# A change to a kernel

A Trainium2 kernel in Tile for eight cores. Each change is traced through the code before it is run; then its result is given, and at the end why.

## The inputs

From the reference program:

~~~python
kernel_name = 'mk_conv_attn_hybrid_d2_conv_nchw256_52d0c3'
~~~

The reference program's inputs, by name, type and shape, before any split over the cores:

~~~text
x: bfloat16 [1, 256, 48, 48]
L0_conv_Wq: bfloat16 [256, 256]
L0_conv_bq: bfloat16 [256]
L0_conv_Wk: bfloat16 [256, 256]
L0_conv_bk: bfloat16 [256]
L0_conv_Wv: bfloat16 [256, 256]
L0_conv_bv: bfloat16 [256]
L0_conv_Wo: bfloat16 [256, 256]
L0_conv_bo: bfloat16 [256]
L1_attn_W0: bfloat16 [256, 256]
L1_attn_b0: bfloat16 [256]
L1_attn_Ws: bfloat16 [256, 64]
L1_attn_bs: bfloat16 [64]
L1_attn_Wqkv: bfloat16 [256, 768]
L1_attn_bqkv: bfloat16 [768]
L1_attn_Wout: bfloat16 [256, 256]
L1_attn_bout: bfloat16 [256]
L1_ffn_Wg: bfloat16 [256, 8]
L1_ffn_bg: bfloat16 [8]
L1_ffn_W1: bfloat16 [8, 256, 1024]
L1_ffn_b1: bfloat16 [8, 1024]
L1_ffn_W2: bfloat16 [8, 1024, 256]
L1_ffn_b2: bfloat16 [8, 256]
~~~

## The kernel

This version passes the check below. Parts that the changes do not touch are left out, as marked.

~~~python
import concourse.bass as bass
import concourse.tile as tile
from concourse import mybir
from concourse.masks import make_identity
ACT = mybir.ActivationFunctionType
ALU = mybir.AluOpType
AX = mybir.AxisListType
F32 = mybir.dt.float32
BF = mybir.dt.bfloat16
I32 = mybir.dt.int32
U32 = mybir.dt.uint32
PSUM = bass.MemoryType.PSUM
GROUPS = [list(range(8))]
NPX = 2304
CAP = 128
LIMIT = 2.0 * (8.0 * 60.0) ** 2 / 1.05
T = 288
NQ = 1152
TT = 96
# ... lines 20 to 25 left out
def kernel(tc, ins, outs):
    nc = tc.nc
    X = ins["x"].rearrange("a c h w -> (a c) (h w)")
    OUT = outs[0].rearrange("a c h w -> (a c) (h w)")
    w = {k: ins[k][:] for k in ins}
    def vec(name):
        return w[name].rearrange("(a n) -> a n", a=1)
    with tc.tile_pool(name="const", bufs=1) as cp, tc.tile_pool(name="work", bufs=1) as wk, tc.tile_pool(name="psT", bufs=1, space=PSUM) as pt:
        def pj(shape, dt=F32):
            return pt.tile(shape, dt, name="pj", tag="pj")
# ... lines 36 to 40 left out
        nc.scalar.dma_start(out=rows_e[2:6, :].rearrange("p (d n) -> p d n", d=2), in_=w["L0_conv_bq"].rearrange("(a b n) -> a b n", b=1, n=64).broadcast_to([4, 2, 64]))
        bvb = cp.tile([128, 256], BF, name="bvb")
        nc.scalar.dma_start(out=bvb[:], in_=vec("L0_conv_bv").broadcast_to([128, 256]))
        nhalf = cp.tile([128, 3, 1], F32, name="nhalf")
        nc.vector.memset(nhalf[:], -0.5)
        xs = cp.tile([128, 2, NPX], BF, name="xs")
        for off, n, a in XCH:
            nc.sync.dma_start(out=xs[:, :, off:off + n], in_=X[:, off:off + n].rearrange("(k p) n -> p k n", p=128))
        wz = cp.tile([128, 512], BF, name="wz")
        nc.vector.memset(wz[:], 0.0)
        idb = cp.tile([128, 128], BF, name="idb")
        make_identity(nc, idb[:])
# ... lines 53 to 56 left out
        def load2(name, n, eng):
            t = cp.tile([128, 2, n], BF, name="ld_" + name)
            eng.dma_start(out=t[:], in_=w[name].rearrange("(k p) n -> p k n", p=128))
# ... lines 60 to 67 left out
        xc = cp.tile([128, 2, 2 * SH + T], BF, name="xc")
        nc.sync.dma_start(out=xc[:, :, 0:SH], in_=X[:, bass.ds(pid * SH + SH, SH)].rearrange("(k p) n -> p k n", p=128))
        nc.sync.dma_start(out=xc[:, :, 2 * SH:2 * SH + T], in_=X[:, bass.ds(pid * T, T)].rearrange("(k p) n -> p k n", p=128))
        nc.sync.dma_start(out=xc[:, :, SH:2 * SH], in_=X[:, 0:SH].rearrange("(k p) n -> p k n", p=128))
# ... lines 72 to 77 stand in the diff
        def vview(t, i):
            return t[:, i, 256:516].rearrange("p (h d) -> p h d", h=4)
        for t in (kvo, kvs):
            for i in range(2):
                nc.gpsimd.memset(vview(t, i)[:, :, 64:65], 1.0)
        wo_n = load2("L0_conv_Wo", 256, nc.sync)
        w0_n = load2("L1_attn_W0", 256, nc.sync)
# ... lines 85 to 87 left out
        wg_n = load2("L1_ffn_Wg", 8, nc.sync)
# ... lines 89 to 91 left out
        def loadrow(name, n):
            t = cp.tile([1, n], BF, name="row_" + name)
            nc.sync.dma_start(out=t[:], in_=vec(name))
            return t
        bo_r = loadrow("L0_conv_bo", 256)
# ... lines 97 to 103 stand in the diff
        w2 = cp.tile([128, 8, 8, 256], BF, name="w2")
        junk = wk.tile([128, 512], BF, name="junk")
        stc = wk.tile([128, 4], F32, name="stc")
        aacc = [wk.tile([128, 2], F32, name="aacc%d" % c) for c in range(len(XCH) - 1)] + [stc[:, 2:4]]
# ... lines 108 to 112 left out
        for c, (off, n, a) in enumerate(XCH):
            nc.scalar.activation(junk[:, 0:a], xs[:, 1, off:off + a], ACT.Copy, scale=1.0 / NPX, accum_out=aacc[c][:, 0:1])
            nc.scalar.activation(junk[:, 0:a], xs[:, 1, off:off + a], ACT.Square, scale=1.0 / 48.0, accum_out=aacc[c][:, 1:2])
            m = (n + 511) // 512
            for j in range(m):
                nc.vector.bn_stats(b0st[:, blk, :], xs[:, 0, off + j * (n // m):off + (j + 1) * (n // m)])
                blk += 1
            nc.vector.bn_stats(b1st[:, c, :], xs[:, 1, off + a:off + n])
        for d, b in ((stc, b0st), (st1, b1st)):
            nc.vector.bn_aggr(d[:, 0:2], b[:])
            nc.vector.scalar_tensor_tensor(d[:, 1:2], d[:, 0:1], d[:, 0:1], d[:, 1:2], ALU.mult, ALU.add)
        xn = cp.tile([128, 2, 2 * SH + T], BF, name="xn")
# ... lines 125 to 127 left out
        wkT = cp.tile([128, 2, 256], BF, name="wkT")
        wvT = cp.tile([128, 2, 256], BF, name="wvT")
        woT = cp.tile([128, 2, 256], BF, name="woT")
        w0T = cp.tile([128, 2, 256], BF, name="w0T")
# ... lines 132 to 138 stand in the diff
        bq2r = cp.tile([1, 768], BF, name="bq2r")
        woutm = cp.tile([128, 2, 4, 256], BF, name="woutm")
        mask4 = cp.tile([128, 4, 64], BF, name="mask4")
        osb = wk.tile([128, QT, 64], BF, name="osb")
        sel0 = cp.tile([8, 128], BF, name="sel0")
        iot = cp.tile([TT, 3, 8], F32, name="iot")
        cap = cp.tile([TT, CAP], BF, name="cap")
        ut = cp.tile([TT, TT], BF, name="ut")
        idw = cp.tile([TT, 3, TT + 8], BF, name="idw")
        idf = cp.tile([128, 128], F32, name="idf")
        with tc.tile_pool(name="psA", bufs=2, space=PSUM) as pa, tc.tile_pool(name="pexp", bufs=7) as pe:
            def big(shape=(128, 2, 512), dt=F32):
                return pa.tile(list(shape), dt, name="s", tag="s")
            def warm(n, ps, rhs):
                for _ in range(n):
                    nc.tensor.matmul(ps[:, 0, 0:rhs.shape[-1]], wz[:, 0:128], rhs, start=True, stop=True)
            def transpose_w(dst, src, eng, ps):
                for co in range(2):
                    for ci in range(2):
                        nc.tensor.transpose(ps[:, ci, co * 128:(co + 1) * 128], src[:, co, ci * 128:(ci + 1) * 128], idb[:])
                eng(dst[:], ps[:])
            op = pa.tile([128, 3, 512], F32, name="o", tag="o", bufs=1)
            wps = big()
            warm(13, wps, wz[:])
            warm(4, wps, xs[:, 0, XCH[2][0]:XCH[2][0] + 512])
            ps = pj([128, 6])
            nc.tensor.matmul(ps[:], rows_e[:], idb[:6, :6], start=True, stop=True)
# ... lines 166 to 168 left out
            for c in range(len(XCH) - 1):
                nc.tensor.matmul(gps[:, 2:4], gmf, aacc[c][:], start=c == 0, stop=False, skip_group_check=True)
            nc.tensor.matmul(gps, gmf, stc[:], start=False, stop=False, skip_group_check=True)
            nc.tensor.matmul(gps[:, 2:4], gmb[:], st1[:], start=False, stop=True, skip_group_check=True)
# ... lines 173 to 175 left out
            nc.vector.tensor_tensor(ve[:], gs[:, :, 0:1], gs[:, :, 0:1], ALU.mult)
            nc.vector.scalar_tensor_tensor(ve[:], gs[:, :, 1:2], 1e-5, ve[:], ALU.add, ALU.subtract)
# ... lines 178 to 219 left out
            with tc.collective(replica_groups=GROUPS, shared_outs=kvg, sems=2) as cc:
                incs = [cc.remote_dma_broadcast_einops(kvg[i], kvo[:, i, :], remote_sem=cc.sems[i], repeat="R p f -> S p R f") for i in range(2)]
                for i in range(2):
                    cc.wait_inc(cc.sems[i], incs[i], acquire=[kvg[i]])
# ... lines 224 to 263 left out
            work = {}
            def wo_T():
# ... lines 266 to 269 left out
                for co in range(2):
                    for m in range(2):
                        nc.tensor.transpose(ps[:, m, co * 128:(co + 1) * 128], wop[:, co, m * 128:(m + 1) * 128], idb[:])
                nc.vector.tensor_copy(woT[:], ps[:])
            ksq = xs[:].rearrange("p k n -> p (k n)").rearrange("p (i n) -> p i n", n=256)
# ... lines 275 to 279 left out
            def squares():
# ... lines 281 to 283 left out
                nc.gpsimd.tensor_tensor(qsq[:], qdf, qdf, ALU.mult)
                nc.gpsimd.tensor_tensor(ksq[:, 0:2], kvs[:, :, 0:256], kvs[:, :, 0:256], ALU.mult)
                for a in range(2):
                    nc.gpsimd.tensor_tensor(ksq[:, 2 + 8 * a:10 + 8 * a], kvg[a][:, :, 0:256], kvg[a][:, :, 0:256], ALU.mult)
            def norms(part):
                if part == 0:
                    nps.append(pj([128, 128]))
                    for t in range(QT):
                        nc.tensor.matmul(nps[0][:, 72 + t:73 + t], qsq[:, t * 128:(t + 1) * 128], ones[:, 0:1], start=True, stop=True)
# ... lines 293 to 295 left out
                if part == 2:
                    nc.vector.tensor_reduce(nrm[:, 0:1], nps[0][:, 0:72], AX.X, ALU.max)
                    nc.vector.tensor_reduce(nrm[:, 1:2], nps[0][:, 72:81], AX.X, ALU.max)
            def bound():
                ps = pj([1, 2, 128])
                for c in range(2):
                    nc.tensor.matmul(ps[:, c, :], nrm[:, c:c + 1], idf[:], start=True, stop=True)
                m2 = wk.tile([1, 2, 1], F32, name="m2")
                nc.vector.tensor_reduce(m2[:], ps[:], AX.X, ALU.max)
                pr = wk.tile([1, 1], F32, name="pr")
                nc.vector.tensor_tensor(pr[:], m2[:, 0, :], m2[:, 1, :], ALU.mult)
                nc.vector.tensor_single_scalar(flag[:], pr[:], LIMIT, ALU.is_le)
            def fold_s():
                ps = pj([128, 2, 64])
# ... lines 310 to 316 stand in the diff
                    nc.tensor.matmul(ps[:], b0c[:, k:k + 1], ws_n[:, k, :], start=k == 0, stop=k == 1)
                nc.vector.tensor_tensor(bws[:], ps[:], bs_r[:], ALU.add)
                ps = pj([TT, 64])
                nc.tensor.matmul(ps[:], ones[0:1, 0:TT], bws[:], start=True, stop=True)
                nc.vector.tensor_copy(bwsb[:], ps[:])
            def fold_qkv(c, m):
                ps = pj([128, 384])
                for k in range(2):
                    nc.tensor.matmul(ps[:], w0T[:, k, c * 128:(c + 1) * 128], wqkv_n[:, k, m * 384:(m + 1) * 384], start=k == 0, stop=k == 1)
                nc.vector.tensor_copy(wq2[:, c, m * 384:(m + 1) * 384], ps[:])
            def fold_bq(m):
                ps = pj([1, 384])
                for k in range(2):
                    nc.tensor.matmul(ps[:], b0c[:, k:k + 1], wqkv_n[:, k, m * 384:(m + 1) * 384], start=k == 0, stop=k == 1)
                nc.vector.tensor_tensor(bq2r[:, m * 384:(m + 1) * 384], ps[:], bqkv_r[:, m * 384:(m + 1) * 384], ALU.add)
            def late_cols():
                ps = pj([128, 66], BF)
                nc.tensor.transpose(ps[:], rows[:], idb[:66, :66])
                nc.vector.tensor_copy(cols[:], ps[:, 0:64])
                nc.vector.tensor_copy(b0c[:], ps[:, 64:66])
            def late_const():
                make_identity(nc, idf[:])
# ... lines 339 to 342 left out
                for b in range(4):
                    r = slice(b * 32, b * 32 + 32)
                    nc.gpsimd.tensor_copy(woutm[r, :, b, :], wout_n[r, :, :])
                nc.gpsimd.memset(sel0[:], 0.0)
                nc.gpsimd.memset(sel0[0:1, :], 1.0)
# ... lines 348 to 351 left out
                cap_i = cp.tile([TT, CAP], I32, name="cap_i")
                nc.gpsimd.iota(cap_i[:], pattern=[[1, CAP]], base=1, channel_multiplier=0)
                nc.gpsimd.tensor_copy(cap[:], cap_i[:])
                nc.gpsimd.memset(ut[:], 1.0)
                nc.gpsimd.affine_select(out=ut[:], in_=ut[:], compare_op=ALU.is_gt, fill=0.0, base=0, pattern=[[1, TT]], channel_multiplier=-1)
                for i in range(3):
                    nc.gpsimd.tensor_copy(idw[:, i, 0:TT], idb[0:TT, 0:TT])
            work[14] = [squares]
# ... lines 360 to 369 stand in the diff
                nc.scalar.activation(p[:], ss.pop(n)[:], ACT.Exp, scale=0.125)
                if n + 2 < NSLOT:
                    ss[n + 2] = scores(n + 2)
                pv(n, p)
                for f in work.get(n, ()):
                    f()
            safe = nc.values_load(flag[0:1, 0:1], min_val=0, max_val=1)
            with tc.If(safe < 1):
# ... lines 378 to 381 left out
                with tc.For_i(0, 18, 1) as t:
                    nc.vector.tensor_copy(kc[:], kva[:, bass.ds(t, 1), :])
                    for j in range(QT):
                        s = big()
                        for r in range(2):
                            h = slice(r * 64, r * 64 + 64)
                            nc.tensor.matmul(s[:, r, 0:256], qdf[h, j * 128:(j + 1) * 128], kc[h, 0, 0:256], start=True, stop=True)
                        nc.vector.tensor_reduce(mt[:, j, :], s[:, :, 0:256], AX.XY, ALU.max)
# ... lines 390 to 394 left out
                ps = pj([128, 128], BF)
                nc.tensor.transpose(ps[:], nm[:].rearrange("p a b -> p (a b)"), idb[:])
# ... lines 397 to 402 left out
                nc.vector.tensor_tensor(pick[:], pick[:], nmt[:].broadcast_to([128, QT, 128]), ALU.mult)
                pf = pick[:].rearrange("p t n -> p (t n)")
                nc.vector.memset(o[:], 0.0)
                with tc.For_i(0, 18, 1) as t:
                    nc.vector.tensor_copy(kc[:], kva[:, bass.ds(t, 1), :])
                    for co in range(2):
                        for c in (0, 4, 8):
                            m = min(4, QT - c)
                            q = slice(c * 128, (c + m) * 128)
                            s = big()
                            for r in range(2):
                                h = slice(r * 64, r * 64 + 64)
                                nc.tensor.matmul(s[:, r, 0:m * 128], kc[h, 0, co * 128:(co + 1) * 128], qdf[h, q], start=True, stop=False)
                                nc.tensor.matmul(s[:, r, 0:m * 128], ones[h, :], pf[h, q], start=False, stop=True)
                            p = pe.tile([128, 2, 512], BF, name="p")
                            nc.scalar.activation(p[:, :, 0:m * 128], s[:, :, 0:m * 128], ACT.Exp, scale=0.125)
                            for r in range(2):
                                v0 = 256 + (2 * co + r) * 65
                                for x in range(m):
                                    j = c + x
                                    b, y = (0, j) if j < 7 else (2, j - 7)
                                    nc.tensor.matmul(o[:, b, y * 65:y * 65 + 65], p[:, r, x * 128:(x + 1) * 128], kc[:, 0, v0:v0 + 65], start=False, stop=False, skip_group_check=True)
# ... lines 425 to 428 left out
            nc.scalar.copy(os_[:].rearrange(f), o[:, 1, 0:455])
            nc.vector.tensor_tensor(os_[:].rearrange(f), o[:, 0, 0:455], os_[:].rearrange(f), ALU.add)
            nc.vector.reciprocal(rd[:, 0:7], os_[:, :, 64:65])
# ... lines 432 to 498 stand in the diff
                sm = wk.tile([TT, 3, 1], F32, name="sm")
# ... lines 500 to 518 stand in the diff
                    nc.vector.scalar_tensor_tensor(smr[:, i, :], sm[:, i, :], -1.0, r1[:, i, :], ALU.mult, ALU.mult)
                    nc.vector.tensor_scalar(sw[:, i, :], se[:, i, :], sm[:, i, :], None, ALU.mult)
                    nc.vector.tensor_scalar(swr[:, i, :], se[:, i, :], smr[:, i, :], None, ALU.mult)
                    for c in (2, 0, 1):
                        lhsT = ones[0:TT, :] if c == 2 else x1[:, i, c * 128:(c + 1) * 128]
                        nc.tensor.matmul(zp[:, c, :], lhsT, (sw if c == 2 else swr)[:, i, :], start=i == 0 and c == 2, stop=i == 2 and c == 1, skip_group_check=True)
                zs = wk.tile([128, 192], BF, name="zs")
                vcopy(zs[:], zp[:].rearrange("p a b -> p (a b)"))
                zall = wk.tile([128, 8, 192], BF, name="zall")
                with tc.collective(replica_groups=GROUPS, shared_outs=[zall[:]], sems=1) as cc:
                    (recv,) = cc.sems
                    inc = cc.remote_dma_broadcast_einops(zall[:], zs[:], remote_sem=recv, repeat="R p f -> S p R f")
                    cc.wait_inc(recv, inc, acquire=[zall[:]])
                swT = wk.tile([64, T], BF, name="swT")
                ps = pm([64, T], BF)
# ... lines 534 to 540 stand in the diff
                for r in range(8):
                    nc.tensor.matmul(zsum[:].rearrange("p a b -> p (a b)"), idb[:], zall[:, r, 0:128], start=r == 0, stop=r == 7)
                den = wk.tile([128, 64], F32, name="den")
                nc.vector.tensor_scalar_add(den[:], dsum[:], 1e-9)
                db = wk.tile([1, 64], BF, name="db")
                scopy(db[:], dsum[0:1, :])
                zb = wk.tile([128, 2, 64], BF, name="zb")
                scopy(zb[:], zsum[:])
                rden = wk.tile([128, 1, 64], F32, name="rden")
# ... lines 550 to 564 stand in the diff
                sc = ph([128, 4, 64])
                for n in range(2):
                    nc.vector.tensor_tensor(qm[:, n], qps_[:, n:n + 1, :].broadcast_to([128, 4, 64]), mr[:], ALU.mult)
# ... lines 568 to 570 left out
                nc.vector.tensor_tensor(vT[:], vps[:], rden[:].broadcast_to([128, 2, 64]), ALU.mult)
                vw = wk.tile([128, 2, 2, 256], BF, name="vw")
                vwp = []
                for g in range(2):
                    ps = pm([128, 2, 256])
                    vwp.append(ps)
# ... lines 577 to 580 left out
                nc.vector.tensor_reduce(smx[:], sc[:], AX.X, ALU.max)
                sd = wk.tile([128, 4, 64], F32, name="sd")
                nc.vector.tensor_tensor(sd[:], sc[:], smx[:].broadcast_to([128, 4, 64]), ALU.subtract)
                scopy(vw[:, 0], vwp[0][:])
                nc.scalar.activation(sd[:], sd[:], ACT.Exp, scale=32.0 ** -0.5)
                scopy(vw[:, 1], vwp[1][:])
                nc.scalar.activation(dum[:, 1:2], sd[0:1, 0, 0:1], ACT.Gelu)
                sz = wk.tile([128, 4, 1], F32, name="sz")
                nc.vector.tensor_reduce(sz[:], sd[:], AX.X, ALU.add)
# ... lines 590 to 596 stand in the diff
                    nc.tensor.transpose(ps[:, g, :], sa[:, 2 * g:2 * g + 2, :].rearrange("p a b -> p (a b)"), idb[:])
                vcopy(aT[:], ps[:])
                mp = pm([64, 256])
                for g in range(2):
                    for n in range(2):
                        nc.tensor.matmul(mp[:], aT[:, g, n * 64:(n + 1) * 64], vw[:, g, n, :], start=g == 0 and n == 0, stop=g == 1 and n == 1)
                ms = wk.tile([64, 256], BF, name="ms")
# ... lines 604 to 637 stand in the diff
                for c in range(2):
                    nc.vector.tensor_tensor(m12[:, c], iot[:], i8f[:, :, c:c + 1].broadcast_to([TT, 3, 8]), ALU.is_equal)
                mask = wk.tile([TT, 3, 8], BF, name="mask")
# ... lines 641 to 648 stand in the diff
                    nc.tensor.matmul(rk[:, i, :], ut[:], mask[:, i, :], start=i == 0, stop=True)
                for i in range(3):
                    nc.tensor.matmul(rk[:, 3, :], ones[0:TT, 0:TT], mask[:, i, :], start=i == 0, stop=i == 2)
                s1 = wk.tile([TT, 3, 8], F32, name="s1")
                nc.vector.scalar_tensor_tensor(s1[:], rk[:, 0:3, :], 1.0, mask[:], ALU.add, ALU.mult)
# ... lines 654 to 755 stand in the diff
~~~

## The check

Each version is built for the chip and then run in the instruction-level simulator with its race detector on. The run must end, and the outputs must be finite and agree with the reference within bounds. A version can fail by a data race, a semaphore race, a deadlock, NaN or inf, wrong values, a read of memory that it has not written, or a refusal by the build. The simulator fills memory that was never written with NaN and refuses most reads of bytes that still belong to an earlier tile. Tile gives a tile its slot at its first write; tiles of one tag take their slots in the order in which the code first writes them, while other ready work may be reordered; a deadlock over slots is found when the kernel is built.

## Change 1, to the kernel above

~~~diff
--- before.py
+++ after.py
@@ -72,6 +72,8 @@
         xo = xc[:, :, 2 * SH:2 * SH + T]
         ones = cp.tile([128, 128], BF, name="ones")
         nc.gpsimd.memset(ones[:], 1.0)
+        one_r = cp.tile([1, T], BF, name="one_r")
+        nc.gpsimd.memset(one_r[:], 1.0)
         kvo = cp.tile([128, 2, 516], BF, name="kvo")
         kva = cp.tile([128, 18, 516], BF, name="kva")
         kvs, kvg = kva[:, 0:2], [kva[:, 2:10], kva[:, 10:18]]
@@ -97,7 +99,8 @@
         bout_r = loadrow("L1_attn_bout", 256)
         bs_r = loadrow("L1_attn_bs", 64)
         bqkv_r = loadrow("L1_attn_bqkv", 768)
-        bg_r = loadrow("L1_ffn_bg", 8)
+        bgb = cp.tile([TT, 8], BF, name="bgb")
+        nc.sync.dma_start(out=bgb[:], in_=vec("L1_ffn_bg").broadcast_to([TT, 8]))
         b2n = cp.tile([8, 256], BF, name="b2n")
         nc.sync.dma_start(out=b2n[:], in_=w["L1_ffn_b2"])
         w1 = cp.tile([128, 8, 2, 1024], BF, name="w1")
@@ -132,7 +135,9 @@
         cole = cp.tile([128, 6], F32, name="cole")
         cols = cp.tile([128, 64], F32, name="cols")
         b0c = cp.tile([128, 2], BF, name="b0c")
+        wsr = cp.tile([128, 2, 64], BF, name="wsr")
         wsf = cp.tile([128, 2, 64], BF, name="wsf")
+        wgf = cp.tile([128, 2, 8], BF, name="wgf")
         bws = cp.tile([1, 64], BF, name="bws")
         bwsb = cp.tile([TT, 64], F32, name="bwsb")
         wq2 = cp.tile([128, 2, 768], BF, name="wq2")
@@ -310,7 +315,12 @@
                 for c in range(2):
                     for k in range(2):
                         nc.tensor.matmul(ps[:, c, :], w0T[:, k, c * 128:(c + 1) * 128], ws_n[:, k, :], start=k == 0, stop=k == 1)
-                nc.vector.tensor_scalar_mul(wsf[:], ps[:], -1.0)
+                nc.vector.tensor_copy(wsr[:], ps[:])
+            def center(dst, src, n):
+                ps = pj([128, 1, n])
+                for k in range(2):
+                    nc.tensor.matmul(ps[:, 0, :], ones[:], src[:, k, :], start=k == 0, stop=k == 1)
+                nc.vector.scalar_tensor_tensor(dst[:], ps[:].broadcast_to([128, 2, n]), -1.0 / 256, src[:], ALU.mult, ALU.add)
             def fold_bs():
                 ps = pj([1, 64])
                 for k in range(2):
@@ -360,10 +370,10 @@
             for t in range(3):
                 work[32 + 2 * t] = [lambda t=t: norms(t)]
             work[40] = [bound]
-            late = [late_cols, late_const, wo_T, lambda: transpose_w(w0T, w0_n, nc.vector.tensor_copy, pj([128, 2, 256], BF)), fold_s, fold_bs]
+            late = [late_cols, late_const, wo_T, lambda: transpose_w(w0T, w0_n, nc.vector.tensor_copy, pj([128, 2, 256], BF)), fold_s, lambda: center(wsf, wsr, 64), fold_bs, lambda: center(wgf, wg_n, 8)]
             late += [lambda c=c, m=m: fold_qkv(c, m) for c in range(2) for m in range(2)] + [lambda: fold_bq(0), lambda: fold_bq(1)]
             for i, f in enumerate(late):
-                work.setdefault(12 + 5 * i, []).append(f)
+                work.setdefault(12 + 4 * i, []).append(f)
             ss = {0: scores(0), 1: scores(1)}
             for n in range(NSLOT):
                 p = pe.tile([128, 2, 512], BF, name="p")
@@ -432,67 +442,76 @@
             nc.vector.reciprocal(rd[:, 7:9], o2[:, :, 64:65])
             nc.vector.tensor_tensor(osb[:, 0:7], os_[:, :, 0:64], rd[:, 0:7].broadcast_to([128, 7, 64]), ALU.mult)
             nc.vector.tensor_tensor(osb[:, 7:9], o2[:, :, 0:64], rd[:, 7:9].broadcast_to([128, 2, 64]), ALU.mult)
-        with tc.tile_pool(name="psU", bufs=1, space=PSUM) as pu, tc.tile_pool(name="psB", bufs=2, space=PSUM) as pb, tc.tile_pool(name="ffn", bufs=2) as fp:
+        with tc.tile_pool(name="psB", bufs=2, space=PSUM) as pb, tc.tile_pool(name="psU", bufs=1, space=PSUM) as pu, tc.tile_pool(name="ffn", bufs=2) as fp:
             def pm(shape, dt=F32):
-                return pb.tile(shape, dt, name="m", tag="m", bufs=3)
-            def copy2(k, dst, src):
-                (nc.vector.tensor_copy, nc.scalar.copy)[k](dst, src)
+                return pb.tile(shape, dt, name="m", tag="m")
             def ph(shape, dt=F32):
-                return pb.tile(shape, dt, name="hp", tag="hp", bufs=3)
-            def warm2(n):
-                ps = ph([128, 256])
+                return pb.tile(shape, dt, name="hp", tag="hp")
+            def warm2(n, ps=None):
+                if ps is None:
+                    ps = ph([128, 256])[:]
                 for _ in range(n):
-                    nc.tensor.matmul(ps[:], wz[:, 0:128], wz[:, 0:256], start=True, stop=True)
-            tt = [pj([TT, 512]), pu.tile([TT, 512], F32, name="pu", tag="pu")]
+                    nc.tensor.matmul(ps, wz[:, 0:128], wz[:, 0:256], start=True, stop=True)
+            pm([128, 512]), pm([128, 512]), ph([128, 512]), ph([128, 512])
+            tk = [pu.tile([128, 512], F32, name="tk%d" % i, tag="tk%d" % i) for i in range(2)]
+            accs = [pj([128, 512]), pu.tile([128, 512], F32, name="pu", tag="pu")]
             def ti(i):
-                return tt[i // 2][:, (i % 2) * 256:(i % 2) * 256 + 256]
+                return tk[i // 2][0:TT, (i % 2) * 256:(i % 2) * 256 + 256]
             def tok(i):
                 return slice(i * TT, (i + 1) * TT)
             def add_t(i, lhsT, rhs, stop=False):
                 nc.tensor.matmul(ti(i), lhsT, rhs, start=False, stop=stop, skip_group_check=True)
-            def stats(st, mv, r, each):
-                def eps_pow(t):
-                    nc.gpsimd.tensor_scalar_add(r[:, t], mv[:, t, 1:2], 1e-5)
-                    nc.gpsimd.tensor_tensor(r[:, t], r[:, t], nhalf[0:TT, t], ALU.pow)
+            def add_c(c, lhsT, rhs, start=False):
+                nc.tensor.matmul(accs[c][:, 0:T], lhsT, rhs, start=start, stop=False, skip_group_check=True)
+            def stats(st, mv, r):
+                def eps_pow(i):
+                    nc.gpsimd.tensor_scalar_add(r[:, i, :], mv[:, i, 1:2], 1e-5)
+                    nc.gpsimd.tensor_tensor(r[:, i, :], r[:, i, :], nhalf[0:TT, i, :], ALU.pow)
                 nc.vector.bn_stats(st[:, 0, :], ti(0))
                 nc.vector.bn_stats(st[:, 1, :], ti(1))
                 nc.vector.bn_aggr(mv[:, 0, :], st[:, 0, :])
-                if each:
-                    eps_pow(slice(0, 1))
+                eps_pow(0)
                 nc.vector.bn_stats(st[:, 2, :], ti(2))
                 nc.vector.bn_aggr(mv[:, 1, :], st[:, 1, :])
-                if each:
-                    eps_pow(slice(1, 2))
+                eps_pow(1)
                 nc.vector.bn_aggr(mv[:, 2, :], st[:, 2, :])
-                eps_pow(slice(2, 3) if each else slice(0, 3))
-            def turn(dst, src, eng, i):
-                ps = pm([128, 2, TT], BF)
+                eps_pow(2)
+            def turn(dst, src, eng, i, pool):
+                ps = pool([128, 2, TT], BF)
                 for k in range(2):
                     nc.tensor.transpose(ps[:, k, :], src[:, i, k * 128:(k + 1) * 128], idb[:TT, :TT])
-                eng(dst[:, :, tok(i)], ps[:])
+                return lambda: eng(dst[:, :, tok(i)], ps[:])
             vcopy, scopy = nc.vector.tensor_copy, nc.scalar.copy
-            order = tc.manual_schedule(engines={mybir.EngineType.PE, mybir.EngineType.Activation, mybir.EngineType.DVE})
-            with order:
+            engines = {mybir.EngineType.PE, mybir.EngineType.Activation, mybir.EngineType.DVE}
+            with tc.manual_schedule(engines=engines):
+                warm2(7, tk[1][:, 256:512])
+                for i in range(3):
+                    for k in range(2):
+                        nc.tensor.matmul(ti(i)[:, k * 128:(k + 1) * 128], xo[:, k, tok(i)], idb[:], start=(i % 2 == 0 and k == 0), stop=False, skip_group_check=True)
+                    add_t(i, ones[0:1, 0:TT], bo_r[:])
+                for c in range(2):
+                    add_c(c, idb[:], xo[:, c, :], start=True)
+                    add_c(c, bo_r[:, c * 128:(c + 1) * 128], one_r[:])
                 oT = wk.tile([128, 2, QT, 32], BF, name="oT")
                 for i in range(3):
-                    ps = pm([128, 3, 2, 32])
+                    ps = (pm, pm, ph)[i]([128, 3, 2, 32])
                     for t in range(3):
                         for a in range(2):
                             nc.tensor.matmul(ps[a * 64:(a + 1) * 64, t].rearrange("p m n -> p (m n)"), osb[:, 3 * i + t, :], idb[:, a * 64:(a + 1) * 64], start=True, stop=True)
                     (vcopy, scopy, vcopy)[i](oT[:, :, 3 * i:3 * i + 3, :].rearrange("p m t n -> p t m n"), ps[:])
-                for i in range(3):
-                    for k in range(2):
-                        nc.tensor.matmul(ti(i)[:, k * 128:(k + 1) * 128], xo[:, k, tok(i)], idb[:], start=(i % 2 == 0 and k == 0), stop=False, skip_group_check=True)
-                    add_t(i, ones[0:1, 0:TT], bo_r[:])
+                warm2(2)
                 for i in range(3):
                     for k in range(2):
                         add_t(i, oT[:, k, 3 * i:3 * i + 3, :].rearrange("p t n -> p (t n)"), woT[:, k, :])
+                for c in range(2):
+                    for k in range(2):
+                        add_c(c, woT[:, k, c * 128:(c + 1) * 128], oT[:, k].rearrange("p t n -> p (t n)"))
                 st1_ = wk.tile([TT, 3, 6], F32, name="ln1s")
                 mv1 = wk.tile([TT, 3, 2], F32, name="ln1m")
                 r1 = wk.tile([TT, 3, 1], F32, name="ln1r")
-                stats(st1_, mv1, r1, False)
+                stats(st1_, mv1, r1)
                 x1 = wk.tile([TT, 3, 256], BF, name="x1")
-                x1T = wk.tile([128, 2, T], BF, name="x1T")
+                tT = wk.tile([128, 2, T], BF, name="tT")
                 sl = wk.tile([TT, 3, 64], F32, name="sl")
                 mx = wk.tile([TT, 3, 1], F32, name="mx")
                 se = wk.tile([TT, 3, 64], BF, name="se")
@@ -500,19 +519,24 @@
                 smr = wk.tile([TT, 3, 1], F32, name="smr")
                 sw = wk.tile([TT, 3, 64], BF, name="sw")
                 swr = wk.tile([TT, 3, 64], BF, name="swr")
+                for c in range(2):
+                    scopy(tT[:, c, :], accs[c][:, 0:T])
+                warm2(6)
+                ps = ph([TT, 3, 64])
+                for i in range(3):
+                    for c in range(2):
+                        nc.tensor.matmul(ps[:, i, :], tT[:, c, tok(i)], wsf[:, c, :], start=c == 0, stop=c == 1)
                 for i in range(3):
                     nc.scalar.activation(x1[:, i, :], ti(i), ACT.Identity, bias=mv1[:, i, 0:1], scale=-1.0)
                 for i in range(3):
-                    turn(x1T, x1, (vcopy, scopy, vcopy)[i], i)
-                    ps = ph([TT, 64])
-                    for k in range(2):
-                        nc.tensor.matmul(ps[:], x1T[:, k, tok(i)], wsf[:, k, :], start=k == 0, stop=k == 1)
-                    nc.vector.scalar_tensor_tensor(sl[:, i, :], ps[:], r1[:, i, :], bwsb[:], ALU.mult, ALU.add)
+                    nc.vector.scalar_tensor_tensor(sl[:, i, :], ps[:, i, :], r1[:, i, :], bwsb[:], ALU.mult, ALU.add)
                     nc.vector.tensor_reduce(mx[:, i, :], sl[:, i, :], AX.X, ALU.max, negate=True)
                     nc.scalar.activation(se[:, i, :], sl[:, i, :], ACT.Exp, bias=mx[:, i, :], accum_out=sm[:, i, :])
                 for i in range(3):
                     add_t(i, ones[0:1, 0:TT], bout_r[:])
-                warm2(5)
+                for c in range(2):
+                    add_c(c, bout_r[:, c * 128:(c + 1) * 128], one_r[:])
+                warm2(8)
                 zp = pm([128, 3, 64])
                 for i in range(3):
                     nc.vector.reciprocal(sm[:, i, :], sm[:, i, :])
@@ -534,7 +558,7 @@
                 for i in range(3):
                     nc.tensor.transpose(ps[:, tok(i)], sw[:, i, :], idb[:TT, :TT])
                 scopy(swT[:], ps[:])
-                warm2(7)
+                warm2(14)
                 dsum, zsum = pm([128, 64]), pm([128, 2, 64])
                 for r in range(8):
                     nc.tensor.matmul(dsum[:], idb[:], zall[:, r, 128:192], start=r == 0, stop=r == 7)
@@ -550,15 +574,16 @@
                 nc.vector.reciprocal(rden[:, 0, :], den[:])
                 mr = wk.tile([128, 4, 64], F32, name="mr")
                 nc.vector.tensor_tensor(mr[:], mask4[:], rden[:].broadcast_to([128, 4, 64]), ALU.mult)
-                def qkv(j):
-                    ps = pm([128, 2, 64])
+                warm2(1)
+                def qkv(j, pool):
+                    ps = pool([128, 2, 64])
                     for n in range(2):
                         m = slice((2 * j + n) * 128, (2 * j + n + 1) * 128)
                         for k in range(2):
                             nc.tensor.matmul(ps[:, n, :], wq2[:, k, m], zb[:, k, :], start=k == 0, stop=False)
                         nc.tensor.matmul(ps[:, n, :], bq2r[:, m], db[:], start=False, stop=True)
                     return ps
-                kps, qps_, vps = qkv(1), qkv(0), qkv(2)
+                kps, qps_, vps = qkv(1, pm), qkv(0, ph), qkv(2, pm)
                 kT2 = wk.tile([128, 2, 64], BF, name="kT2")
                 nc.vector.tensor_tensor(kT2[:], kps[:], rden[:].broadcast_to([128, 2, 64]), ALU.mult)
                 qm = wk.tile([128, 2, 4, 64], BF, name="qm")
@@ -590,7 +615,7 @@
                 nc.vector.reciprocal(sz[:], sz[:])
                 sa = wk.tile([128, 4, 64], BF, name="sa")
                 nc.vector.tensor_tensor(sa[:], sd[:], sz[:].broadcast_to([128, 4, 64]), ALU.mult)
-                warm2(8)
+                warm2(10)
                 aT = wk.tile([128, 2, 128], BF, name="aT")
                 ps = pm([128, 2, 128], BF)
                 for g in range(2):
@@ -604,34 +629,40 @@
                 vcopy(ms[:], mp[:])
                 for i in range(3):
                     add_t(i, swT[:, tok(i)], ms[:], stop=i > 0)
-                warm2(9)
+                for c in range(2):
+                    add_c(c, ms[:, c * 128:(c + 1) * 128], swT[:])
                 st2_ = wk.tile([TT, 3, 6], F32, name="ln2s")
                 mv2 = wk.tile([TT, 3, 2], F32, name="ln2m")
                 r2 = wk.tile([TT, 3, 1], F32, name="ln2r")
-                stats(st2_, mv2, r2, True)
+                stats(st2_, mv2, r2)
+                for c in range(2):
+                    scopy(tT[:, c, :], accs[c][:, 0:T])
+                warm2(7)
+                lg = ph([TT, 3, 8])
+                for i in range(3):
+                    for c in range(2):
+                        nc.tensor.matmul(lg[:, i, :], tT[:, c, tok(i)], wgf[:, c, :], start=c == 0, stop=c == 1)
+                warm2(8)
                 x2 = wk.tile([TT, 3, 256], BF, name="x2")
-                nmr = wk.tile([TT, 1], F32, name="nmr")
                 x2T = wk.tile([128, 2, T], BF, name="x2T")
-                t1 = wk.tile([TT, 3, 256], F32, name="t1")
+                nmr = wk.tile([TT, 3, 1], F32, name="nmr")
                 nc.vector.tensor_scalar(x2[:, 0, :], ti(0), mv2[:, 0, 0:1], r2[:, 0, :], ALU.subtract, ALU.mult)
-                nc.vector.scalar_tensor_tensor(nmr[:], mv2[:, 1, 0:1], -1.0, r2[:, 1, :], ALU.mult, ALU.mult)
-                nc.scalar.activation(x2[:, 1, :], ti(1), ACT.Identity, bias=nmr[:], scale=r2[:, 1, :])
-                nc.vector.tensor_scalar(x2[:, 2, :], ti(2), mv2[:, 2, 0:1], r2[:, 2, :], ALU.subtract, ALU.mult)
-                lgp = []
+                for i in (1, 2):
+                    nc.vector.scalar_tensor_tensor(nmr[:, i, :], mv2[:, i, 0:1], -1.0, r2[:, i, :], ALU.mult, ALU.mult)
+                    nc.scalar.activation(x2[:, i, :], ti(i), ACT.Identity, bias=nmr[:, i, :], scale=r2[:, i, :])
+                evs = [turn(x2T, x2, scopy, i, (pm, ph, pm)[i]) for i in range(3)]
+                for f in evs:
+                    f()
+                warm2(2)
+                lgs = wk.tile([TT, 3, 8], F32, name="lgs")
                 t8 = wk.tile([TT, 3, 8], F32, name="t8")
                 i8 = wk.tile([TT, 3, 8], U32, name="i8")
                 for i in range(3):
-                    turn(x2T, x2, (vcopy, scopy, vcopy)[i], i)
-                    lg = ph([TT, 8])
-                    for k in range(2):
-                        nc.tensor.matmul(lg[:], x2T[:, k, tok(i)], wg_n[:, k, :], start=k == 0, stop=False)
-                    nc.tensor.matmul(lg[:], ones[0:1, 0:TT], bg_r[:], start=False, stop=True)
-                    lgp.append(lg)
-                for i in range(3):
-                    scopy(t1[:, i, :], ti(i))
-                for i in range(3):
-                    nc.vector.max(t8[:, i, :], lgp[i][:])
-                    nc.vector.max_index(i8[:, i, :], t8[:, i, :], lgp[i][:])
+                    nc.vector.scalar_tensor_tensor(lgs[:, i, :], lg[:, i, :], r2[:, i, :], bgb[:], ALU.mult, ALU.add)
+                for i in range(3):
+                    nc.vector.max(t8[:, i, :], lgs[:, i, :])
+                for i in range(3):
+                    nc.vector.max_index(i8[:, i, :], t8[:, i, :], lgs[:, i, :])
                 i8f = wk.tile([TT, 3, 2], F32, name="i8f")
                 vcopy(i8f[:], i8[:, :, 0:2])
                 m12 = wk.tile([TT, 2, 3, 8], F32, name="m12")
@@ -641,8 +672,28 @@
                 nc.vector.tensor_tensor(mask[:], m12[:, 0], m12[:, 1], ALU.add)
                 dlt = wk.tile([TT, 3, 1], F32, name="dlt")
                 nc.vector.tensor_tensor(dlt[:], t8[:, :, 0:1], t8[:, :, 1:2], ALU.subtract)
+                dm = wk.tile([TT, 3, 8], F32, name="dm")
+                nc.vector.tensor_tensor(dm[:], m12[:, 0], m12[:, 1], ALU.subtract)
+                up0 = {}
+                def dense_up(t):
+                    hp = cyc_h([128, T])
+                    for k in range(2):
+                        nc.tensor.matmul(hp[:], w1[:, 0, k, t * 128:(t + 1) * 128], x2T[:, k, :], start=k == 0, stop=k == 1)
+                    up0[t] = fp.tile([128, T], BF, name="hf", bufs=8)
+                    nc.scalar.activation(up0[t][:], hp[:], ACT.Gelu, bias=cols[:, t:t + 1])
+                turns = {"m": 0, "h": 0}
+                def cyc(tag, spare):
+                    def f(shape, dt=F32):
+                        turns[tag] += 1
+                        if turns[tag] % 3 == 0:
+                            return pu.tile(shape, dt, name=spare, tag=spare)
+                        return (pm if tag == "m" else ph)(shape, dt)
+                    return f
+                cyc_m, cyc_h = cyc("m", "tk0"), cyc("h", "tk1")
+                dense_up(0)
+                dense_up(1)
                 nc.scalar.activation(dlt[:], dlt[:], ACT.Tanh, scale=0.5)
-                rk = pm([TT, 4, 8])
+                rk = cyc_m([TT, 4, 8])
                 for i in range(3):
                     for j in range(i):
                         nc.tensor.matmul(rk[:, i, :], ones[0:TT, 0:TT], mask[:, j, :], start=j == 0, stop=False)
@@ -654,102 +705,116 @@
                 cm = wk.tile([1, 1], F32, name="cm")
                 nc.vector.tensor_reduce(cm[:], rk[0:1, 3, 1:8], AX.X, ALU.max)
                 fits = wk.tile([1, 1], I32, name="fits")
+                def perm(s1e, shift=0.0):
+                    pt_ = fp.tile([TT, 3, CAP], BF, name="perm", bufs=3)
+                    for i in range(3):
+                        if shift:
+                            nc.vector.tensor_scalar(pt_[:, i, :], cap[:], s1e[:, i, :], -shift, ALU.subtract, ALU.is_equal)
+                        else:
+                            nc.vector.tensor_scalar(pt_[:, i, :], cap[:], s1e[:, i, :], None, ALU.is_equal)
+                    return pt_
+                def pick_in(pt_, eng):
+                    ps = cyc_m([128, 2, CAP])
+                    for k in range(2):
+                        for i in range(3):
+                            nc.tensor.matmul(ps[:, k, :], x2[:, i, k * 128:(k + 1) * 128], pt_[:, i, :], start=i == 0, stop=i == 2)
+                    xg = fp.tile([128, 2, CAP], BF, name="xg")
+                    return xg, lambda: eng(xg[:], ps[:])
+                def spread_out(pt_, wcol):
+                    ps = cyc_m([128, 3, TT + 8])
+                    for i in range(3):
+                        nc.tensor.matmul(ps[:, i, :], pt_[:, i, :], idw[:, i, :], start=True, stop=True)
+                    g = fp.tile([128, 1], F32, name="g")
+                    nc.vector.tensor_reduce(g[:], ps[:, :, TT + wcol], AX.X, ALU.add)
+                    pw = fp.tile([128, 3, TT], BF, name="pw")
+                    nc.vector.tensor_scalar(pw[:], ps[:, :, 0:TT], g[:], None, ALU.mult)
+                    return pw
+                def expert_up(xg, w1e, bcol):
+                    hs = fp.tile([128, 8, CAP], BF, name="hs")
+                    for t in range(8):
+                        hp = cyc_h([128, CAP])
+                        for k in range(2):
+                            nc.tensor.matmul(hp[:], w1e[:, k, t * 128:(t + 1) * 128], xg[:, k, :], start=k == 0, stop=k == 1)
+                        nc.scalar.activation(hs[:, t, :], hp[:], ACT.Gelu, bias=bcol[:, t:t + 1])
+                    return hs
+                def expert_down(hs, pw, w2e):
+                    ps = cyc_m([128, 256])
+                    for t in range(8):
+                        nc.tensor.matmul(ps[:], hs[:, t, :], w2e[:, t, :], start=t == 0, stop=t == 7)
+                    y = fp.tile([128, 256], BF, name="y")
+                    vcopy(y[:], ps[:])
+                    for c in range(2):
+                        add_c(c, y[:, c * 128:(c + 1) * 128], pw[:].rearrange("p i n -> p (i n)"))
+                perms = {1: perm(s1[:, :, 1:2])}
+                for t in range(2, 6):
+                    dense_up(t)
+                g1 = wk.tile([TT, 3, 1], F32, name="g1")
+                nc.vector.tensor_scalar(g1[:], dlt[:], 0.5, 0.5, ALU.mult, ALU.add)
+                nc.vector.tensor_tensor(dm[:], dm[:], g1[:].broadcast_to([TT, 3, 8]), ALU.mult)
+                nc.vector.tensor_tensor(idw[:, :, TT:TT + 8], dm[:], m12[:, 1], ALU.add)
                 nc.vector.tensor_single_scalar(fits[:], cm[:], float(CAP), ALU.is_le)
-            accs = [pj([128, 512]), pu.tile([128, 512], F32, name="pu", tag="pu")]
-            perms = [None] * 8
-            def perm(e, s1e, shift=0.0):
-                pt_ = fp.tile([TT, 3, CAP], BF, name="perm")
-                for i in range(3):
-                    if shift:
-                        nc.vector.tensor_scalar(pt_[:, i, :], cap[:], s1e[:, i, :], -shift, ALU.subtract, ALU.is_equal)
-                    else:
-                        nc.vector.tensor_scalar(pt_[:, i, :], cap[:], s1e[:, i, :], None, ALU.is_equal)
-                return pt_
-            def pick_in(pt_, eng):
-                ps = pm([128, 2, CAP])
-                for k in range(2):
-                    for i in range(3):
-                        nc.tensor.matmul(ps[:, k, :], x2[:, i, k * 128:(k + 1) * 128], pt_[:, i, :], start=i == 0, stop=i == 2)
-                xg = fp.tile([128, 2, CAP], BF, name="xg")
-                eng(xg[:], ps[:])
-                return xg
-            def spread_out(pt_, wcol):
-                ps = pm([128, 3, TT + 8])
-                for i in range(3):
-                    nc.tensor.matmul(ps[:, i, :], pt_[:, i, :], idw[:, i, :], start=True, stop=True)
-                g = fp.tile([128, 1], F32, name="g")
-                nc.vector.tensor_reduce(g[:], ps[:, :, TT + wcol], AX.X, ALU.add)
-                pw = fp.tile([128, 3, TT], BF, name="pw")
-                nc.vector.tensor_scalar(pw[:], ps[:, :, 0:TT], g[:], None, ALU.mult)
-                return pw
-            def expert_up(xg, w1e, bcol):
-                hs = fp.tile([128, 8, CAP], BF, name="hs")
+                xg1, ev = pick_in(perms[1], vcopy)
+                ev()
+                xgs, pws = {1: xg1}, {}
+                wdp = cyc_m([8, T], BF)
+                for i in range(3):
+                    nc.tensor.transpose(wdp[:, tok(i)], idw[:, i, TT:TT + 8], idb[:TT, :TT])
+                wdT = wk.tile([8, T], BF, name="wdT")
+                vcopy(wdT[:], wdp[:])
+                for t in range(6, 8):
+                    dense_up(t)
+                ps = cyc_m([128, T])
+                nc.tensor.matmul(ps[:], sel0[:], wdT[:], start=True, stop=True)
+                wb = wk.tile([128, T], BF, name="wb")
+                vcopy(wb[:], ps[:])
+                hws = []
                 for t in range(8):
-                    hp = ph([128, CAP])
-                    for k in range(2):
-                        nc.tensor.matmul(hp[:], w1e[:, k, t * 128:(t + 1) * 128], xg[:, k, :], start=k == 0, stop=k == 1)
-                    nc.scalar.activation(hs[:, t, :], hp[:], ACT.Gelu, bias=bcol[:, t:t + 1])
-                return hs
-            def expert_down(hs, pw, w2e):
-                ps = pm([128, 256])
+                    hw = fp.tile([128, T], BF, name="hw", bufs=8)
+                    nc.vector.tensor_tensor(hw[:], up0[t][:], wb[:], ALU.mult)
+                    hws.append(hw)
+                    if t == 1:
+                        perms[2] = perm(s1[:, :, 2:3])
+                hss = {1: expert_up(xgs[1], w1[:, 1], cols[:, 8:16])}
+                for c in range(2):
+                    add_c(c, b2n[:, c * 128:(c + 1) * 128], wdT[:])
                 for t in range(8):
-                    nc.tensor.matmul(ps[:], hs[:, t, :], w2e[:, t, :], start=t == 0, stop=t == 7)
-                y = fp.tile([128, 256], BF, name="y")
-                vcopy(y[:], ps[:])
-                for c in range(2):
-                    nc.tensor.matmul(accs[c][:, 0:T], y[:, c * 128:(c + 1) * 128], pw[:].rearrange("p i n -> p (i n)"), start=False, stop=False, skip_group_check=True)
-            perms[1] = perm(1, s1[:, :, 1:2])
-            g1 = wk.tile([TT, 3, 1], F32, name="g1")
-            nc.vector.tensor_scalar(g1[:], dlt[:], 0.5, 0.5, ALU.mult, ALU.add)
-            dm = wk.tile([TT, 3, 8], F32, name="dm")
-            nc.vector.tensor_tensor(dm[:], m12[:, 0], m12[:, 1], ALU.subtract)
-            nc.vector.tensor_tensor(dm[:], dm[:], g1[:].broadcast_to([TT, 3, 8]), ALU.mult)
-            nc.vector.tensor_tensor(idw[:, :, TT:TT + 8], dm[:], m12[:, 1], ALU.add)
-            wdp = pm([8, T], BF)
-            for i in range(3):
-                nc.tensor.transpose(wdp[:, tok(i)], idw[:, i, TT:TT + 8], idb[:TT, :TT])
-            wdT = wk.tile([8, T], BF, name="wdT")
-            vcopy(wdT[:], wdp[:])
-            ps = pm([128, T])
-            nc.tensor.matmul(ps[:], sel0[:], wdT[:], start=True, stop=True)
-            wb = wk.tile([128, T], BF, name="wb")
-            vcopy(wb[:], ps[:])
-            xgs, pws = {1: pick_in(perms[1], scopy)}, {}
-            hws = []
-            for t in range(8):
-                hp = ph([128, T])
-                for k in range(2):
-                    nc.tensor.matmul(hp[:], w1[:, 0, k, t * 128:(t + 1) * 128], x2T[:, k, :], start=k == 0, stop=k == 1)
-                hf = fp.tile([128, T], BF, name="hf")
-                nc.scalar.activation(hf[:], hp[:], ACT.Gelu, bias=cols[:, t:t + 1])
-                hw = fp.tile([128, T], BF, name="hw", bufs=8)
-                nc.vector.tensor_tensor(hw[:], hf[:], wb[:], ALU.mult)
-                hws.append(hw)
-            perms[2] = perm(2, s1[:, :, 2:3])
-            hss = {1: expert_up(xgs[1], w1[:, 1], cols[:, 8:16])}
-            for c in range(2):
-                for i in range(3):
-                    nc.tensor.matmul(accs[c][:, tok(i)], t1[:, i, c * 128:(c + 1) * 128], idf[:TT, :TT], start=i == 0, stop=False, skip_group_check=True)
-                nc.tensor.matmul(accs[c][:, 0:T], b2n[:, c * 128:(c + 1) * 128], wdT[:], start=False, stop=False, skip_group_check=True)
-            for t in range(8):
-                for c in range(2):
-                    nc.tensor.matmul(accs[c][:, 0:T], w2[:, 0, t, c * 128:(c + 1) * 128], hws[t][:], start=False, stop=False, skip_group_check=True)
+                    for c in range(2):
+                        add_c(c, w2[:, 0, t, c * 128:(c + 1) * 128], hws[t][:])
             for e in range(1, 8):
                 if e < 7:
-                    xgs[e + 1] = pick_in(perms[e + 1], scopy if e % 2 else vcopy)
+                    xgs[e + 1], ev = pick_in(perms[e + 1], scopy if e % 2 else vcopy)
+                    ev()
                 if e < 6:
-                    perms[e + 2] = perm(e + 2, s1[:, :, e + 2:e + 3])
+                    perms[e + 2] = perm(s1[:, :, e + 2:e + 3])
                 pws[e] = spread_out(perms[e], e)
                 if e < 7:
                     hss[e + 1] = expert_up(xgs[e + 1], w1[:, e + 1], cols[:, 8 * e + 8:8 * e + 16])
                 expert_down(hss[e], pws[e], w2[:, e])
+            fit = nc.values_load(fits[0:1, 0:1], min_val=0, max_val=1)
+            with tc.If(fit < 1):
+                kf = kva[:].rearrange("p i n -> p (i n)")
+                w1e = kf[:, 0:2048].rearrange("p (a k n) -> p a k n", a=1, k=2)
+                w2e = kf[:, 2048:4096].rearrange("p (a t n) -> p a t n", a=1, t=8)
+                s1e = wk.tile([TT, 3, 1], F32, name="s1e")
+                b1e = wk.tile([128, 1, 8], F32, name="b1e")
+                with tc.For_i(1, 8, 1) as e:
+                    nc.gpsimd.tensor_copy(w1e, w1[:, bass.ds(e, 1)])
+                    nc.vector.tensor_copy(w2e, w2[:, bass.ds(e, 1)])
+                    nc.vector.tensor_copy(s1e[:], s1[:, :, bass.ds(e, 1)])
+                    nc.vector.tensor_copy(b1e[:], cols[:].rearrange("p (e t) -> p e t", t=8)[:, bass.ds(e, 1), :])
+                    nc.vector.tensor_copy(idw[:, :, TT:TT + 1], idw[:, :, TT:TT + 8][:, :, bass.ds(e, 1)])
+                    for p in range(1, (T + CAP - 1) // CAP):
+                        pt_ = perm(s1e, float(p * CAP))
+                        xg, ev = pick_in(pt_, vcopy)
+                        ev()
+                        expert_down(expert_up(xg, w1e[:, 0], b1e[:, 0]), spread_out(pt_, 0), w2e[:, 0])
             fo = wk.tile([128, 2, T], BF, name="fo")
             vcopy(fo[:, 0, :], accs[0][:, 0:T])
             scopy(fo[:, 1, :], accs[1][:, 0:T])
-            fall = xs[:].rearrange("p k n -> p (k n)").rearrange("p (r c n) -> p r c n", r=8, c=2)
-            with tc.collective(replica_groups=GROUPS, shared_outs=[fall], sems=1) as cc:
-                (recv,) = cc.sems
-                inc = cc.remote_dma_broadcast_einops(fall.rearrange("p r c n -> p r (c n)"), fo[:].rearrange("p c n -> p (c n)"), remote_sem=recv, repeat="R p f -> S p R f")
-                cc.wait_inc(recv, inc, acquire=[fall])
+            fall = xs[:].rearrange("p k n -> p (k n)").rearrange("p (c r n) -> p c r n", r=8, c=2)
+            with tc.collective(replica_groups=GROUPS, shared_outs=[fall[:, 0], fall[:, 1]], sems=2) as cc:
+                incs = [cc.remote_dma_broadcast_einops(fall[:, c], fo[:, c, :], remote_sem=cc.sems[c], repeat="R p f -> S p R f") for c in range(2)]
+                for c in range(2):
+                    cc.wait_inc(cc.sems[c], incs[c], acquire=[fall[:, c]])
             for c in range(2):
-                (nc.sync, nc.scalar)[c].dma_start(out=OUT[c * 128:(c + 1) * 128, :].rearrange("p (r n) -> p r n", r=8), in_=fall[:, :, c, :])
+                (nc.sync, nc.scalar)[c].dma_start(out=OUT[c * 128:(c + 1) * 128, :].rearrange("p (r n) -> p r n", r=8), in_=fall[:, c])
~~~

### Trace

1. Hunks in order.
   - `one_r` [1,T] BF is added.
   - `bg_r` becomes `bgb` [TT,8], filled by a broadcast DMA.
   - `wsr` and `wgf` are added.
   - `fold_s` now writes `wsr`, and a new `center` uses tag `pj`.
   - `late` grows from 12 to 14 entries, with stride 4 in place of 5.
   - The tail pools change: tags `m` and `hp` drop from 3 slots to 2, and `tk0` and `tk1` appear. `accs` now lives in `pj` and `pu` from the start of the tail.
   - `stats` and `turn` are rewritten. Scores and router logits come from `tT` and the centred weights.
   - Warm counts change, and `qkv` takes a pool.
   - `dense_up`, the `cyc` rotation and the first expert move into the manual schedule.
   - An overflow `If` is added, and the last collective is split over two semaphores.

2. PSUM space. `pj` 1, `m` 2, `hp` 2, `tk0`, `tk1` and `pu` 3 make 8 banks. The Trainium skill gives 8 banks of 2 KiB, and [128,512] fp32 is exactly one. The four bare `pm`/`ph` calls are never written, so they take no slot. It fits.

3. Work slots. Entries fall at 12, 16, 20, ..., 64; the last used to fall at 12+5*11 = 67, so none lies past a slot that ran before. Order: `w0T` transpose at 24, `fold_s` at 28, `center(wsf)` at 32, `fold_bs` at 36, `center(wgf)` at 40. `wsr` is written before `center` reads it.

4. Does `center` at 32 deadlock on `pj`? `norms(0)` at 32 takes the one `pj` slot as `nps[0]`, which is read last in `norms(2)` at 36. `center` is appended after `norms(0)`, so its first matmul must wait for that release. No printed line puts this phase under a manual schedule. The matmuls of `norms(1)` and `norms(2)` write a tile that already has its slot and need nothing from `wsf`, so they can go ahead. `fold_bs` is appended after `norms(2)` and `center(wgf)` after `bound`. No cycle.

5. Is `center` right? `ones` sums each column over 256 channels onto every partition, and dst = src − sum/256. Then t·(W − colmean) = t·W − mean(t)·sum(W) = (t−mean)·W. The old path had x1 = mean − t and a negated `wsf`: the same value. `scalar_tensor_tensor` has one PSUM input (`ps`) and one SBUF input, which is legal. `lg*r2 + bgb` equals the old normalised logit plus bias, and `bgb` is a whole [TT,8] tile. Rounding moves a little (bf16 t and bf16 centred weights in place of bf16 x2), of the same relative size as before.

6. `has_written` in `tk`. `warm2(7, tk[1][:, 256:512])` sets bits in columns 256–511. Then `ti(0)` k=0 starts bank tk0; `ti(0)` k=1 and `ti(1)` find cleared bits in partitions 0–95 and overwrite. `ti(2)` k=0 starts tk1 and k=1 overwrites. Nothing reads the warm columns or partitions 96–127.

7. `accs`. `add_c(c, idb[:], xo[:, c, :], start=True)` covers 128 partitions by 288 columns. Then come `bo_r` (K=1, with `one_r`), `woT`·`oT` (9*32 = 288 columns), `bout_r`, `ms` [64,128]·`swT` [64,288], `b2n`·`wdT`, and the experts. These are the transposes of the terms added to `ti`, so the removed `t1` transpose is replaced in full. No other start reaches those two banks, and no printed tail line takes another `pj`. The mid-group reads by `scopy(tT...)` are ordered by Tile, and the skill page allows a synchronised read of a partial sum.

8. Two-slot rotation of `m`, in PE order.
   - The oT pieces take two and are drained by `vcopy` and `scopy`.
   - `zp` waits for the first and the `swT` transpose for the second.
   - `dsum` waits for `zs`, `zsum` for `swT`.
   - `kps` waits for `den` and `db`; `vps` waits for `zb`.
   - `vwp[0]` waits for `kT2`, `vwp[1]` for `vT`.
   - `aT` and `mp` wait for the two `vw` copies.
   - Turns 0 and 2 wait for the `aT` and `ms` copies.
   
   Every reader stands earlier in its own engine's order.

9. Rotation of `hp`. Warm tiles have no reader. The scores tile is drained by the three `sl` operations before `warm2(14)` needs its slot. `qps_` and `sc` take two after `warm2(1)`, whose matmuls free it.
   
   Is `lg` a trap? `lg` can hold one slot while `warm2(8)`, turn 1 and `warm2(2)` follow. Turn 1 takes the warm slot. `warm2(2)` takes whichever slot is free first: turn 1's after `evs[1]`, an earlier ACT copy, or `lg`'s after the `lgs` operations. If a slot waits for `lg`, the `lgs` operations need only `r2`, `lg` and `bgb`, none of which depends on the turns. No cycle.

10. `cyc`. `cyc_h` calls 1 and 2 use `hp`; call 3 (`dense_up(2)`) uses `tk1`, free after x2[2] has read `ti(2)`. `cyc_m`: `rk` 1, pick 2, `wdp` 3 on `tk0`, free after x2[0] and x2[1]. No `ti` read comes later. `wb` is 4 and waits for `rk`, drained by `s1` and `cm`. Expert 1 uses 5, 6, 7; expert 6 uses 20, 21, 22; expert 7 uses 23 and 24. `cyc_h` is looked up when called, after its definition.

11. Engine orders in the manual part. PE: `dense_up` 0–1, `rk`, 2–5, pick, `wdp`, 6–7, `wb`, expert 1 up, `add_c`. ACT: two Gelus, Tanh, the others. DVE: mask, s1, perm 1, `g1` (after Tanh), `idw`, xg1, `wdT`, `wb`, `hw`. Tanh needs only `dlt`; Gelus need PE. `hf` has 8 slots for the 8 live `up0`. `perm` has 3 for perms e, e+1, e+2: at e=2, perms[4] waits for `spread_out(1)`, already written. No engine waits on its own later line.

12. Other operands. `r[:, i, :]` and `nhalf[0:TT, i, :]` are [96,1] in SBUF, legal on GpSimd. `turn` captures its own `ps`. `dm` precedes `g1` and is multiplied after it. `idw`'s last 8 columns are written before the transposes. The operands of the matmuls that the change adds or rewrites are BF, their accumulators fp32.

13. Overflow block. `kva` has 18*516 = 9288 columns and 4096 are used; attention is done with them. The shapes are w1e [128,1,2,1024], w2e [128,1,8,256] and b1e [128,1,8]. For e = 1..7 the copy into `idw` column TT never reads column TT. Shifts are p = 1, 2. Tiles inside the loop are drained inside it. `fits` is written by DVE before `values_load`. Legal whether or not it is taken.

14. Last collective. 2*8*288 = 4608 = 2*2304. `fall[:, c]` is [128,8,288] and `fo[:, c, :]` [128,288]. Each half has its own semaphore and its own `wait_inc` with `acquire=[fall[:, c]]`; each output DMA reads the matching half. No shared count is left.

15. SBUF growth: `hf` +3456 B, `perm` +768 B, small rows about 1 to 2 KiB, and `t1` −3072 B. Growth is small, and the sum cannot be formed from the printed lines.

16. Weighing. The riskiest access is the reuse of `tk0` and `tk1` by `cyc` while `ti` data is live; it closes at the `x2` operations, the last `ti` readers, which precede every spare call. Next is `center` on `pj` between the norms, closed by `norms` needing nothing from it. Router rounding is a small residual risk. The forecast is a pass.

Verdict before the run: it passes the check (chance of passing: 77 in 100).

### Result

The version passed the check.

## Why change 1 passed

A near version read memory that it had not written, or went out of bounds:

~~~text
concourse.bass_interp.WorkerFailure: Worker process crashed during simulation: 1 (exit code 1), 2 (exit code 1), 3 (exit code 1), 4 (exit code 1), 5 (exit code 1), 6 (exit code 1), 7 (exit code 1), 8 (exit code 1)
Worker 1 raised RuntimeError: Attempt to read data for psum tensor tk1_2344 (id: 127) accessed memory that's potentially conflicting with
- s_2074 (line 156, id: 108)
(The other workers' errors are in this exception's `raised`, and on stderr.)
~~~

From that version to this one:

~~~diff
--- before.py
+++ after.py
@@ -449,9 +449,8 @@
                 return pb.tile(shape, dt, name="hp", tag="hp")
             def warm2(n, ps=None):
-                start = ps is None
-                if start:
+                if ps is None:
                     ps = ph([128, 256])[:]
                 for _ in range(n):
-                    nc.tensor.matmul(ps, wz[:, 0:128], wz[:, 0:256], start=start, stop=True, skip_group_check=True)
+                    nc.tensor.matmul(ps, wz[:, 0:128], wz[:, 0:256], start=True, stop=True)
             pm([128, 512]), pm([128, 512]), ph([128, 512]), ph([128, 512])
             tk = [pu.tile([128, 512], F32, name="tk%d" % i, tag="tk%d" % i) for i in range(2)]
@@ -486,4 +485,5 @@
             engines = {mybir.EngineType.PE, mybir.EngineType.Activation, mybir.EngineType.DVE}
             with tc.manual_schedule(engines=engines):
+                warm2(7, tk[1][:, 256:512])
                 for i in range(3):
                     for k in range(2):
@@ -493,5 +493,4 @@
                     add_c(c, idb[:], xo[:, c, :], start=True)
                     add_c(c, bo_r[:, c * 128:(c + 1) * 128], one_r[:])
-                warm2(5, tk[1][:, 256:512])
                 oT = wk.tile([128, 2, QT, 32], BF, name="oT")
                 for i in range(3):
~~~

The place that the near version broke is the first access to columns 256 to 511 of `tk[1]`, a new full-bank tile whose bank earlier held a tile of the attention phase. Here the first instruction of the manual schedule is `warm2(7, tk[1][:, 256:512])`, and `warm2` issues its matmuls with `start=True`. That write overwrites columns 256 to 511 on all 128 partitions. Later `start=(i % 2 == 0 and k == 0)` for i = 2 clears the bank's bits on partitions 0 to 95, the three quadrants that it writes; that matmul and `ti(2)` k=1 overwrite, and the later terms add.

In the near version `start = ps is None` made `start` False whenever a tile was passed, and the call `warm2(5, tk[1][:, 256:512])` stood after the `ti` fill. That fill names only `tk[i // 2][0:TT, ...]`, and of tk1 only `ti(2)`, columns 0 to 255. The start of `ti(2)` k=0 had cleared the bank's written bits on partitions 0 to 95 only. The warm matmuls write all 128 partitions, so by the written-bits rule the first of the five, with `start=False`, overwrote on 0 to 95, but on 96 to 127 it added wherever the earlier tile's bits were still set, onto columns 256 to 511 that no instruction had written as tk1. The message does not give the partitions. An accumulating matmul reads its destination, and the message says just that: a read of `tk1_2344` conflicting with `s_2074`, a tile of tag `s` from the closed score pool.

The deciding rule is the check's refusal to read bytes of an earlier tile. The PSUM skill page supplies the accumulate-or-overwrite rule.

On a chip. No chip run of this version is shown, and a pass in the simulator leaves that open.

The trace in hindsight. The forecast was right. Step 6 decided it: it places the warm matmuls first and follows the clear by `ti(2)` k=0, but it does not say that their own `start=True` keeps them from reading the old `s` bytes. Step 16 ranks the later reuse of tk0 and tk1 as riskiest; the near run failed at the first use of tk1's columns 256 to 511 instead.

Step 6, "`ti(0)` k=1 and `ti(1)` find cleared bits in partitions 0–95", recounts: 96 rows are three whole quadrants.

The pass settles the space that step 15 could not sum and the rounding doubt of step 5, for the inputs run. Whether the overflow arm of step 13 was taken is not shown. Steps 4 and 7 rest partly on left-out lines for other `pj` uses. Step 7 is too wide in one sentence: "These are the transposes of the terms added to `ti`" holds for the terms up to `ms`·`swT`, while `b2n`·`wdT` and the experts are never added to `ti`; its conclusion that the `t1` transpose is replaced stands.

To carry over. When warm-up matmuls are pointed at part of a live accumulator tile, check that they start a group, or that every element they name has its written bits clear or was already written under that tile, and that no start, theirs included, clears the bits under a sum still to be added to.
